# A change to a kernel

A Trainium2 kernel in Tile for eight cores. Each change is traced through the code before it is run; then its result is given, and at the end why.

## The inputs

From the reference program:

~~~python
kernel_name = 'mk_perceiver_d1_seqx_r2_31ae89'
~~~

The reference program's inputs, by name, type and shape, before any split over the cores:

~~~text
x: bfloat16 [16, 128, 512]
ctx_1024: bfloat16 [16, 2048, 512]
L0_attn_Wq_down: bfloat16 [512, 1024]
L0_attn_Wk_down: bfloat16 [512, 1024]
L0_attn_Wv_down: bfloat16 [512, 1024]
L0_attn_Wq_up_c: bfloat16 [64, 16]
L0_attn_Wq_up_e: bfloat16 [64, 16]
L0_attn_Wk_up_c: bfloat16 [64, 16]
L0_attn_Wk_up_e: bfloat16 [64, 16]
L0_attn_Wv_up: bfloat16 [64, 32]
L0_attn_Wc: bfloat16 [512, 512]
L0_ffn_Wr: bfloat16 [8, 512]
L0_ffn_A: bfloat16 [8, 64, 512]
L0_ffn_Bw: bfloat16 [8, 512, 64]
~~~

## The kernel

This version passes the check below.

~~~python
import math
import numpy as np
from concourse import mybir
A8 = ("core_a", "core_b", "hbm")
A4 = ("core_a", "core_b")
BF = mybir.dt.bfloat16
F16 = mybir.dt.float16
F32 = mybir.dt.float32
AF = mybir.ActivationFunctionType
OP = mybir.AluOpType
X = mybir.AxisListType.X
ALL = [list(range(8))]
def input_shard_spec():
    return {
        "x": (A8, None, None),
        "ctx_1024": (A8, None, None),
        "L0_attn_Wq_down": (None, A8),
        "L0_attn_Wk_down": (None, A8),
        "L0_attn_Wv_down": (None, A8),
        "L0_ffn_A": (A4, None, "hbm"),
        "L0_ffn_Bw": (A4, "hbm", None),
    }
def _rope_tables():
    inv = 1.0 / 10000.0 ** (np.arange(0, 16, 2, dtype=np.float32) / 16)
    f = np.arange(128, dtype=np.float32)[:, None] * inv[None, :]
    emb = np.concatenate([f, f], -1)
    c, s = np.cos(emb), np.sin(emb)
    s[:, 0::2] *= -1.0
    return np.concatenate([c, s], -1).astype(np.float32)
PE, ACT, DVE, POOL = "PE", "ACT", "DVE", "POOL"
class _Op:
    __slots__ = ("dur", "deps", "fn", "after", "alloc", "uses", "lag", "eng", "start", "end", "level", "n")
class _Plan:
    def __init__(self, slots):
        self.ops = []
        self.slots = {k: [0.0] * n for k, n in slots.items()}
        self.users = {}
        self.tag = {}
    def op(self, eng, dur, deps, fn, after=0.0, alloc=None, uses=(), lag=0.0):
        o = _Op()
        o.dur = eng if isinstance(eng, dict) else {eng: dur}
        o.deps, o.fn, o.after, o.uses, o.lag = list(deps), fn, after, list(uses), lag
        o.alloc = None
        if alloc:
            tag, key = alloc
            self.tag[key] = tag
            o.alloc = key
            o.uses.append(key)
        for k in o.uses:
            self.users.setdefault(k, []).append(o)
        o.start = o.end = o.eng = None
        o.n = len(self.ops)
        self.ops.append(o)
        return o
    @staticmethod
    def lat(a, b):
        if a == b:
            return 0.0 if a == PE else 0.07
        return 0.19 if a == PE else 0.14
    def run(self):
        succ = {o.n: [] for o in self.ops}
        for o in self.ops:
            for d in o.deps:
                succ[d.n].append(o)
        for o in reversed(self.ops):
            o.level = min(o.dur.values()) + o.lag + max([0.12 + q.level for q in succ[o.n]], default=0.0)
        free = {PE: 0.0, ACT: 1.4, DVE: 0.5, POOL: 4.0}
        left = list(self.ops)
        order = []
        while left:
            best = {}
            for o in left:
                if any(d.end is None for d in o.deps):
                    continue
                slot_t = 0.0
                if o.alloc:
                    sl = self.slots[self.tag[o.alloc]]
                    if not sl:
                        continue
                    slot_t = min(sl)
                pick = None
                for e, dur in o.dur.items():
                    t = max([o.after, free[e], slot_t] + [d.end + d.lag + self.lat(d.eng, e) for d in o.deps])
                    if pick is None or t + dur < pick[0] + pick[2]:
                        pick = (t, e, dur)
                t, e, dur = pick
                best.setdefault(e, []).append((t, o, dur))
            assert best, "no op can run"
            e = min(best, key=lambda k: min(c[0] for c in best[k]))
            t0 = min(c[0] for c in best[e])
            t, o, dur = max((c for c in best[e] if c[0] <= t0 + 0.1), key=lambda c: c[1].level)
            o.start, o.end, o.eng = t, t + dur, e
            free[e] = o.end
            if o.alloc:
                sl = self.slots[self.tag[o.alloc]]
                sl.remove(min(sl))
            for k in o.uses:
                if all(u.end is not None for u in self.users[k]):
                    self.slots[self.tag[k]].append(max(u.end for u in self.users[k]) + 0.1)
            left.remove(o)
            order.append(o)
        order.sort(key=lambda o: (o.start, o.n))
        return order
def kernel(tc, ins, outs):
    nc = tc.nc
    out = outs[0]
    V, S, G, T = nc.vector, nc.scalar, nc.gpsimd, nc.tensor
    ET = mybir.EngineType
    scale = 1.0 / math.sqrt(32.0)
    with (
        tc.sbuf_pool(name="const", bufs=1) as cp,
        tc.sbuf_pool(name="work", bufs=2) as wp,
        tc.sbuf_pool(name="stat", bufs=4) as st,
        tc.psum_pool(name="spp", bufs=1) as spp,
        tc.psum_pool(name="gpp", bufs=4) as gpp,
    ):
        S.preload_act_table_set("natural_log_exp_and_others")
        xs = cp.tile([128, 2, 512], BF, name="xs")
        nc.sync.dma_start(out=xs[:], in_=ins["x"].rearrange("b t d -> t b d"))
        wd = cp.tile([128, 3, 4, 128], BF, name="wd")
        for i, n in enumerate("qkv"):
            nc.sync.dma_start(out=wd[:, i], in_=ins[f"L0_attn_W{n}_down"].rearrange("(j p) h -> p j h", p=128))
        up = cp.tile([128, 3, 32], BF, name="up")
        for i, lo, n in ((0, 0, "Wq_up_c"), (0, 16, "Wq_up_e"), (1, 0, "Wk_up_c"), (1, 16, "Wk_up_e"), (2, 0, "Wv_up")):
            w = ins["L0_attn_" + n]
            nc.sync.dma_start(out=up[:, i, lo:lo + w.shape[1]],
                              in_=w[:, :].unsqueeze(0).to_broadcast([2, 64, w.shape[1]]))
        cx = [[cp.tile([128, 4, 512], BF, name=f"cx{b}{c}") for c in range(4)] for b in range(2)]
        def load_ctx(b, c):
            nc.sync.dma_start(
                out=cx[b][c][:],
                in_=ins["ctx_1024"][b, 512 * c:512 * c + 512, :].rearrange("(p a) d -> p a d", p=128),
            )
        load_ctx(0, 0)
        load_ctx(0, 1)
        load_ctx(0, 2)
        load_ctx(0, 3)
        for c in range(4):
            load_ctx(1, c)
        fa = cp.tile([128, 256], BF, name="fa")
        nc.sync.dma_start(out=fa[:], in_=ins["L0_ffn_A"].rearrange("e r h -> (e r) h"))
        fb = cp.tile([128, 2, 2, 64], BF, name="fb")
        for e in range(2):
            nc.sync.dma_start(out=fb[:, :, e, :], in_=ins["L0_ffn_Bw"][e].rearrange("(k p) r -> p k r", p=128))
        wc = cp.tile([128, 4, 512], BF, name="wc")
        nc.sync.dma_start(out=wc[:], in_=ins["L0_attn_Wc"].rearrange("(j p) d -> p j d", p=128))
        ib = cp.tile([128, 128], BF, name="ib")
        V.memset(ib[:], 0.0)
        G.affine_select(out=ib[:], in_=ib[:], compare_op=OP.not_equal, fill=1.0, base=0,
                        pattern=[[-1, 128]], channel_multiplier=1)
        upb = cp.tile([128, 3, 64], BF, name="upb")
        V.memset(upb[:], 0.0)
        ih = cp.tile([128, 128], F16, name="ih")
        V.memset(ih[:], 0.0)
        G.affine_select(out=ih[:], in_=ih[:], compare_op=OP.not_equal, fill=1.0, base=0,
                        pattern=[[-1, 128]], channel_multiplier=1)
        eps = cp.tile([128, 1], F32, name="eps")
        V.memset(eps[:], 1e-5)
        wz = cp.tile([128, 512], BF, name="wz")
        V.memset(wz[:], 0.0)
        wps = gpp.tile([128, 512], F32, name="g")
        for _ in range(11):
            T.matmul(wps[:], wz[:, 0:128], wz[:], start=True, stop=True)
        rope = cp.tile([128, 32], F32, name="rope")
        G.dma_start(out=rope[:], in_=nc.inline_tensor(_rope_tables(), name="rope_tab")[:, :])
        wr = cp.tile([8, 512], BF, name="wr")
        G.dma_start(out=wr[:], in_=ins["L0_ffn_Wr"][:, :])
        mask = cp.tile([128, 4, 128], BF, name="mask")
        G.memset(mask[:], 0.0)
        G.affine_select(out=mask[:], in_=mask[:], compare_op=OP.is_ge, fill=-1e30, base=0,
                        pattern=[[0, 4], [-1, 128]], channel_multiplier=1)
        maskT = cp.tile([128, 4, 128], BF, name="maskT")
        G.memset(maskT[:], 0.0)
        G.affine_select(out=maskT[:], in_=maskT[:], compare_op=OP.is_ge, fill=-1e30, base=0,
                        pattern=[[0, 4], [1, 128]], channel_multiplier=-1)
        noh = cp.tile([128, 8, 128], BF, name="noh")
        G.memset(noh[:], 0.0)
        G.affine_select(out=noh[:], in_=noh[:], compare_op=OP.not_equal, fill=-1.0, base=0,
                        pattern=[[-1, 8], [0, 128]], channel_multiplier=1)
        vaug = [cp.tile([128, 16, 33], F16, name=f"vaug{b}") for b in range(2)]
        mxb = [[cp.tile([128, 128], BF, name=f"mxb{b}{i}") for i in range(2)] for b in range(2)]
        for b in range(2):
            G.memset(vaug[b][:, :, 32:33], 1.0)
            for i in range(2):
                G.memset(mxb[b][i][:], 0.0)
        pl = _Plan({"g": 4, "sp": 1})
        op = pl.op
        M = {}
        HV = {DVE: 0.33, ACT: 0.48}
        C = 0.066
        def cpy(eng, dst, src):
            if eng == ACT:
                S.copy(dst, src)
            else:
                V.tensor_copy(dst, src)
        def evac(dst, key, src, deps, cost=HV):
            o = op(cost, 0, deps, None, uses=[key])
            o.fn = lambda: cpy(o.eng, dst, src())
            return o
        def ps(key, shape, dt=F32):
            M[key] = gpp.tile(shape, dt, name="g")
            return M[key]
        def layernorm(key, src, deps, fn, after=0.0, dur=0.46):
            s6 = cp.tile([128, 6], F32, name=f"s6{key}")
            mv = cp.tile([128, 2], F32, name=f"mv{key}")
            ls = cp.tile([128, 1], F32, name=f"ls{key}")
            rs = cp.tile([128, 1], F32, name=f"rs{key}")
            a = op(DVE, 0.6, deps, lambda: V.bn_stats(out=s6[:], in_=src), after=after)
            a = op(DVE, 0.08, [a], lambda: V.bn_aggr(out=mv[:], in_=s6[:]))
            a = op(ACT, 0.19, [a], lambda: S.activation(ls[:], mv[:, 1:2], AF.Ln, bias=eps[:], scale=1.0))
            a = op(ACT, 0.1, [a], lambda: S.activation(rs[:], ls[:], AF.Exp, scale=-0.5))
            return op(DVE, dur, [a], lambda: fn(mv, rs))
        def transpose4(key, dst, src, ident, dt, deps, after=0.0, cost=HV):
            def go():
                tp = ps(key, [128, 512], dt)
                for j in range(4):
                    T.transpose(tp[:, 128 * j:128 * j + 128], src(j), ident[:])
            a = op(PE, 4 * C, deps, go, after=after, alloc=("g", key))
            return evac(dst, key, lambda: M[key][:], [a], cost)
        xr = [cp.tile([128, 16, 128], F16, name=f"xr{b}") for b in range(2)]
        xr_done = [None, None]
        def prep_x(b):
            xn = cp.tile([128, 16, 32], F16, name=f"xnp{b}")
            xd = cp.tile([128, 16, 4, 32], F16, name=f"xd{b}")
            def norm(mv, rs):
                V.tensor_scalar(out=xn[:].rearrange("p (c s) i -> p c s i", s=2),
                                in0=xs[:, b].rearrange("p (c i s) -> p c s i", c=8, s=2),
                                scalar1=mv[:, 0:1], scalar2=rs[:], op0=OP.subtract, op1=OP.mult)
            nrm = layernorm(f"x{b}", xs[:, b], [], norm, after=2.7)
            res = []
            for h in range(2):
                key = f"xr{b}{h}"
                def dup(h=h):
                    V.tensor_copy(xd[:, 8 * h:8 * h + 8],
                                  xn[:, 8 * h:8 * h + 8].unsqueeze(2).to_broadcast([128, 8, 4, 32]))
                def tr(h=h, key=key):
                    tp = ps(key, [128, 8, 128], F16)
                    for k in range(8):
                        T.transpose(tp[:, k, :], xd[:, 8 * h + k].rearrange("p g i -> p (g i)"), ih[:])
                d = op(DVE, 0.34, [nrm], dup)
                t = op(PE, 8 * C, [d], tr, alloc=("g", key))
                res.append(evac(xr[b][:, 8 * h:8 * h + 8, :], key, lambda key=key: M[key][:], [t],
                                {DVE: 0.6, ACT: 0.9}))
            xr_done[b] = res
        wsend = cp.tile([128, 768], F16, name="wsend")
        wall = cp.tile([128, 8, 768], F16, name="wall")
        fsend = cp.tile([128, 512], F16, name="fsend")
        fall = cp.tile([128, 8, 512], F16, name="fall")
        wrT = cp.tile([128, 4, 8], BF, name="wrT")
        def gather(dst, src):
            with tc.collective(replica_groups=ALL, shared_outs=[dst[:]], sems=1) as cc:
                (recv,) = cc.sems
                inc = cc.remote_dma_broadcast_einops(dst[:], src[:], remote_sem=recv, repeat="R p f -> S p R f")
                cc.wait_inc(recv, inc, acquire=[dst[:]])
        def prep_weights():
            wdT = cp.tile([128, 3, 512], BF, name="wdT")
            def fill():
                for hp in range(2):
                    V.tensor_copy(upb[64 * hp:64 * hp + 64, :, 32 * hp:32 * hp + 32], up[64 * hp:64 * hp + 64])
            f = op(DVE, 0.24, [], fill, after=6.6)
            outs_ = []
            for i in range(3):
                e = transpose4(f"wdT{i}", wdT[:, i], lambda j, i=i: wd[:, i, j, :], ib, BF, [], after=4.6 + 0.75 * i)
                key = f"fold{i}"
                def fold(i=i, key=key):
                    mm = ps(key, [128, 512])
                    for j in range(4):
                        T.matmul(mm[:, 64 * j:64 * j + 64], wdT[:, i, 128 * j:128 * j + 128], upb[:, i, :],
                                 start=True, stop=True)
                m = op(PE, 0.15, [e, f], fold, alloc=("g", key))
                outs_.append(evac(wsend[:, 256 * i:256 * i + 256], key, lambda key=key: M[key][:, 0:256], [m],
                                  {DVE: 0.33, ACT: 0.27}))
            return op(POOL, 1.0, outs_, lambda: gather(wall, wsend), lag=6.0)
        def prep_ffn():
            def tr():
                tp = ps("ff", [128, 512], BF)
                for k in range(2):
                    T.transpose(tp[:, 128 * k:128 * k + 128], fa[:, 128 * k:128 * k + 128], ib[:])
                for k in range(2):
                    T.transpose(tp[:, 256 + 128 * k:384 + 128 * k], fb[:, k].rearrange("p e r -> p (e r)"), ib[:])
            def trw():
                tp = ps("wr", [128, 512], BF)
                for j in range(4):
                    T.transpose(tp[:, 8 * j:8 * j + 8], wr[:, 128 * j:128 * j + 128], ib[0:8, 0:8])
            t = op(PE, 4 * C, [], tr, after=20.0, alloc=("g", "ff"))
            e = evac(fsend[:], "ff", lambda: M["ff"][:], [t])
            t = op(PE, 0.1, [], trw, after=20.0, alloc=("g", "wr"))
            w = evac(wrT[:].rearrange("p a b -> p (a b)"), "wr", lambda: M["wr"][:, 0:32], [t], {DVE: 0.09, ACT: 0.1})
            g = op(POOL, 1.0, [e], lambda: gather(fall, fsend), lag=5.0)
            return g, w
        def xattn(b, wall_dep):
            cts = {}
            nm4 = cp.tile([128, 4], F32, name=f"nm4{b}")
            nm = cp.tile([128, 1], F32, name=f"nm{b}")
            z4 = cp.tile([128, 4], F32, name=f"z4{b}")
            z = cp.tile([128, 1], F32, name=f"z{b}")
            rz = cp.tile([128, 1], F32, name=f"rz{b}")
            P = wp.tile([128, 16, 4, 32], F16, name="P")
            x1 = cp.tile([128, 512], F32, name=f"x1{b}")
            sk, ok = f"sp{b}", f"o{b}"
            reds = []
            for c in range(4):
                def flip(c=c):
                    cts[c] = wp.tile([128, 4, 8, 32, 2], BF, name="ct", bufs=4)
                    V.transpose(cts[c][:].rearrange("p a c j s -> p (a c j s)").bitcast(F32),
                                cx[b][c][:].rearrange("p a d -> p (a d)").bitcast(F32))
                def scores(c=c):
                    if c == 0:
                        M[sk] = spp.tile([128, 4, 512], F32, name="sp")
                    for k in range(16):
                        for g in range(4):
                            r = slice(32 * g, 32 * g + 32)
                            T.matmul(M[sk][:, g, 128 * c:128 * c + 128], xr[b][r, k, :],
                                     cts[c][r, :, k // 2, :, k % 2],
                                     start=(k == 0), stop=(k == 15), tile_position=(32 * g, 0))
                def red(c=c):
                    V.tensor_reduce(out=nm4[:, c:c + 1], in_=M[sk][:, :, 128 * c:128 * c + 128],
                                    axis=mybir.AxisListType.XY, op=OP.max, negate=True)
                f = op(DVE, 1.14, [], flip, after=(7.8 if b == 0 else 14.2) + 1.6 * c)
                s = op(PE, 16 * C, [f] + xr_done[b] + ([reds[0][1]] if c else []), scores,
                       alloc=("sp", sk) if c == 0 else None, uses=[sk] if c else ())
                reds.append((op(DVE, 0.6, [s], red, uses=[sk]), s))
            n = op(DVE, 0.08, [r for r, _ in reds],
                   lambda: V.tensor_reduce(out=nm[:], in_=nm4[:], axis=X, op=OP.min))
            pvs, exps = [], []
            for c in range(4):
                def expo(c=c):
                    S.activation(P[:, 4 * c:4 * c + 4].rearrange("p a g j -> p g a j"),
                                 M[sk][:, :, 128 * c:128 * c + 128].rearrange("p g (a j) -> p g a j", j=32),
                                 AF.Exp, bias=nm[:], scale=1.0, accum_out=z4[:, c:c + 1])
                e = op(ACT, 0.66, [n], expo, uses=[sk])
                exps.append(e)
                pT = cp.tile([128, 512], F16, name=f"pT{b}{c}")
                v = transpose4(f"pT{b}{c}", pT[:], lambda a, c=c: P[:, 4 * c + a].rearrange("p g j -> p (g j)"),
                               ih, F16, [e])
                def pv(c=c, pT=pT):
                    if c == 0:
                        ps(ok, [128, 512])
                    for a in range(4):
                        T.matmul(M[ok][:], pT[:, 128 * a:128 * a + 128], cx[b][c][:, a, :],
                                 start=(c == 0 and a == 0), stop=(c == 3 and a == 3))
                pvs.append(op(PE, 16 * C, [v] + pvs[-1:], pv, alloc=("g", ok) if c == 0 else None,
                              uses=[ok] if c else ()))
            d = op(DVE, 0.08, exps, lambda: V.tensor_reduce(out=z[:], in_=z4[:], axis=X, op=OP.add))
            d = op(DVE, 0.08, [d], lambda: V.reciprocal(rz[:], z[:]))
            d = op(DVE, 0.66, [d, pvs[-1]],
                   lambda: V.scalar_tensor_tensor(out=x1[:], in0=M[ok][:], scalar=rz[:], in1=xs[:, b],
                                                  op0=OP.mult, op1=OP.add), uses=[ok])
            return x1, d
        def ln_T(key, src, deps):
            xn = cp.tile([128, 512], F16, name=f"xn{key}")
            xT = cp.tile([128, 512], F16, name=f"xT{key}")
            a = layernorm(key, src[:], deps, lambda mv, rs: V.tensor_scalar(
                out=xn[:], in0=src[:], scalar1=mv[:, 0:1], scalar2=rs[:], op0=OP.subtract, op1=OP.mult))
            t = transpose4("T" + key, xT[:], lambda j: xn[:, 128 * j:128 * j + 128], ih, F16, [a])
            return xn, a, xT, t
        def tail(b, x1, x1d, wall_dep, ffn_dep, wr_dep):
            xn, _, x1T, x1Td = ln_T(f"a{b}", x1, [x1d])
            qk, vd = [], None
            cb = rope[:, 0:16].unsqueeze(1).to_broadcast([128, 16, 16])
            for i in (0, 1, 2):
                key = f"proj{b}{i}"
                def proj(i=i, key=key):
                    mm = ps(key, [128, 512])
                    for j in range(4):
                        T.matmul(mm[:], x1T[:, 128 * j:128 * j + 128],
                                 wall[:, :, 256 * i + 64 * j:256 * i + 64 * j + 64], start=(j == 0), stop=(j == 3))
                p = op(PE, 16 * C, [x1Td, wall_dep], proj, alloc=("g", key))
                m3 = lambda key=key: M[key][:].rearrange("p (h d) -> p h d", d=32)
                if i == 2:
                    vd = evac(vaug[b][:, :, 0:32], key, m3, [p], {ACT: 0.48, DVE: 0.6})
                    continue
                q = cp.tile([128, 16, 32], F16, name=f"q{b}{i}")
                t1 = cp.tile([128, 16, 16], F16, name=f"t1{b}{i}")
                t2 = cp.tile([128, 16, 16], F16, name=f"t2{b}{i}")
                c = evac(q[:, :, 0:16], key, lambda m3=m3: m3()[:, :, 0:16], [p], {ACT: 0.27})
                def rot(m3=m3, q=q, t1=t1, t2=t2):
                    V.tensor_tensor(out=t1[:], in0=m3()[:, :, 16:32], in1=cb, op=OP.mult)
                    for par in range(2):
                        sb_ = rope[:, 16 + par:32:2].unsqueeze(1).to_broadcast([128, 16, 8])
                        V.tensor_tensor(out=t2[:, :, par::2], in0=m3()[:, :, 17 - par:32:2], in1=sb_, op=OP.mult)
                    V.tensor_tensor(out=q[:, :, 16:32], in0=t1[:], in1=t2[:], op=OP.add)
                r = op(DVE, 1.07, [p], rot, uses=[key])
                qT = cp.tile([128, 512], F16, name=f"qT{b}{i}")
                t = transpose4(f"qT{b}{i}", qT[:], lambda j, q=q: q[:, 4 * j:4 * j + 4, :].rearrange("p h d -> p (h d)"),
                               ih, F16, [c, r])
                qk.append((qT, t))
            (qT, qd), (kT, kd) = qk
            yn = cp.tile([128, 4, 4, 32], F16, name=f"yn{b}")
            yds = []
            for gp in range(2):
                mxs = []
                for gi in range(2):
                    g = 2 * gp + gi
                    key = f"s{b}{g}"
                    r = slice(32 * g, 32 * g + 32)
                    def srow(g=g, key=key, r=r):
                        mm = ps(key, [128, 4, 128])
                        T.matmul(mm[:].rearrange("p a b -> p (a b)"), ib[:], mask[:].rearrange("p a b -> p (a b)"),
                                 start=True, stop=False)
                        for bb in range(4):
                            T.matmul(mm[:, bb, :], qT[r, 128 * bb:128 * bb + 128], kT[r, 128 * bb:128 * bb + 128],
                                     start=False, stop=(bb == 3), tile_position=(32 * g, 0))
                    s = op(PE, 8 * C, [qd, kd], srow, alloc=("g", key))
                    mxs.append(op(DVE, 0.6, [s], lambda gi=gi, gp=gp, key=key: V.tensor_reduce(
                        out=mxb[b][gp][:, 4 * gi:4 * gi + 4], in_=M[key][:], axis=X, op=OP.max), uses=[key]))
                key = f"mx{b}{gp}"
                mxT = cp.tile([128, 128], BF, name=f"mxT{b}{gp}")
                def mtr(gp=gp, key=key):
                    T.transpose(ps(key, [128, 128], BF)[:], mxb[b][gp][:], ib[:])
                t = op(PE, C, mxs, mtr, alloc=("g", key))
                mt = evac(mxT[:], key, lambda key=key: M[key][:], [t], {DVE: 0.13, ACT: 0.16})
                es, pTs = [], []
                for gi in range(2):
                    g = 2 * gp + gi
                    key = f"st{b}{g}"
                    r = slice(32 * g, 32 * g + 32)
                    pT = cp.tile([128, 4, 128], F16, name=f"pt2{b}{g}")
                    def scol(g=g, gi=gi, key=key, r=r, mxT=mxT):
                        mm = ps(key, [128, 4, 128])
                        T.matmul(mm[:].rearrange("p a b -> p (a b)"), ib[:], maskT[:].rearrange("p a b -> p (a b)"),
                                 start=True, stop=False)
                        for bb in range(4):
                            T.matmul(mm[:, bb, :], kT[r, 128 * bb:128 * bb + 128], qT[r, 128 * bb:128 * bb + 128],
                                     start=False, stop=False, tile_position=(32 * g, 0))
                        for bb in range(4):
                            T.matmul(mm[:, bb, :], noh[:, 4 * gi + bb, :], mxT[:], start=False, stop=(bb == 3))
                    s = op(PE, 12 * C, [mt], scol, alloc=("g", key))
                    es.append(op(ACT, 0.57, [s], lambda key=key, pT=pT: S.activation(
                        pT[:], M[key][:], AF.Exp, scale=scale), uses=[key]))
                    pTs.append(pT)
                key = f"yp{b}{gp}"
                def pv(gp=gp, key=key, pTs=pTs):
                    yp = ps(key, [128, 2, 4, 33])
                    for gi in range(2):
                        for bb in range(4):
                            T.matmul(yp[:, gi, bb, :], pTs[gi][:, bb, :], vaug[b][:, 4 * bb + 2 * gp + gi, :],
                                     start=True, stop=True)
                p = op(PE, 8 * 0.06, es + [vd], pv, alloc=("g", key))
                rz = cp.tile([128, 2, 4, 1], F32, name=f"rzy{b}{gp}")
                def ynorm(gp=gp, key=key, rz=rz):
                    yp = M[key]
                    V.reciprocal(rz[:], yp[:, :, :, 32:33])
                    V.tensor_tensor(out=yn[:, :, 2 * gp:2 * gp + 2, :].rearrange("p b g d -> p g b d"),
                                    in0=yp[:, :, :, 0:32], in1=rz[:].to_broadcast([128, 2, 4, 32]), op=OP.mult)
                yds.append(op(DVE, 0.55, [p], ynorm, uses=[key]))
            yT = cp.tile([128, 512], F16, name=f"yT{b}")
            yTd = transpose4(f"yT{b}", yT[:], lambda j: yn[:, j].rearrange("p g d -> p (g d)"), ih, F16, yds)
            x2 = cp.tile([128, 512], F32, name=f"x2{b}")
            ck = f"c{b}"
            def cproj():
                mm = ps(ck, [128, 512])
                for j in range(4):
                    T.matmul(mm[:], yT[:, 128 * j:128 * j + 128], wc[:, j, :], start=(j == 0), stop=(j == 3))
            c = op(PE, 16 * C, [yTd], cproj, alloc=("g", ck))
            x2d = op(DVE, 0.6, [c], lambda: V.tensor_tensor(out=x2[:], in0=M[ck][:], in1=x1[:], op=OP.add), uses=[ck])
            xn2, xn2d, x2T, x2Td = ln_T(f"f{b}", x2, [x2d])
            r2 = cp.tile([128, 512], F32, name=f"r2{b}")
            r2d = op(POOL, 1.1, [xn2d, x2d], lambda: G.tensor_tensor(out=r2[:], in0=x2[:], in1=xn2[:], op=OP.add))
            gc = cp.tile([128, 4], F32, name=f"gc{b}")
            m8 = cp.tile([128, 8], F32, name=f"m8{b}")
            ge = cp.tile([128, 8], F32, name=f"ge{b}")
            ex = cp.tile([128, 8], F32, name=f"ex{b}")
            gs = cp.tile([128, 8], F32, name=f"gs{b}")
            gz = cp.tile([128, 1], F32, name=f"gz{b}")
            gr = cp.tile([128, 1], F32, name=f"gr{b}")
            lk = f"lg{b}"
            def logits():
                lg = ps(lk, [128, 8])
                for j in range(4):
                    T.matmul(lg[:], x2T[:, 128 * j:128 * j + 1].to_broadcast([128, 128]), wrT[:, j, :],
                             start=(j == 0), stop=(j == 3))
            def top():
                V.max(out=m8[:], in_=M[lk][:])
                V.tensor_scalar(out=ge[:], in0=M[lk][:], scalar1=m8[:, 0:1], scalar2=None, op0=OP.subtract)
            def gates():
                V.scalar_tensor_tensor(out=gs[:], in0=M[lk][:], scalar=m8[:, 1:2], in1=ex[:], op0=OP.is_ge,
                                       op1=OP.mult, accum_out=gz[:])
                V.reciprocal(gr[:], gz[:])
                for hp in range(2):
                    r = slice(64 * hp, 64 * hp + 64)
                    V.tensor_scalar(out=gc[r, :], in0=gs[r, hp::2], scalar1=gr[r, :], scalar2=None, op0=OP.mult)
            l = op(PE, 0.15, [x2Td, wr_dep], logits, alloc=("g", lk))
            l = op(DVE, 0.3, [l], top, uses=[lk])
            l = op(ACT, 0.19, [l], lambda: S.activation(ex[:], ge[:], AF.Exp))
            gd = op(DVE, 0.7, [l], gates, uses=[lk])
            mk = f"mid{b}"
            def midp():
                mid = ps(mk, [128, 4, 128])
                for c in range(4):
                    for j in range(4):
                        T.matmul(mid[:, c, :], fall[:, 2 * c + j // 2, 128 * (j % 2):128 + 128 * (j % 2)],
                                 x2T[:, 128 * j:128 * j + 128], start=(j == 0), stop=(j == 3))
            m = op(PE, 16 * C, [x2Td, ffn_dep], midp, alloc=("g", mk))
            mg = cp.tile([128, 4, 128], F16, name=f"mg{b}")
            md = op(DVE, 0.6, [m, gd], lambda: V.tensor_tensor(
                out=mg[:], in0=M[mk][:], in1=gc[:].unsqueeze(2).to_broadcast([128, 4, 128]), op=OP.mult), uses=[mk])
            fk = f"fo{b}"
            def outp():
                fo = ps(fk, [128, 2, 256])
                for c in range(4):
                    T.matmul(fo[:], mg[:, c, :], fall[:, 2 * c:2 * c + 2, 256:512], start=(c == 0), stop=(c == 3))
            f = op(PE, 16 * C, [md], outp, alloc=("g", fk))
            res = cp.tile([128, 512], BF, name=f"res{b}")
            rd = op(DVE, 0.6, [f, r2d], lambda: V.tensor_tensor(
                out=res[:], in0=M[fk][:].rearrange("p a b -> p (a b)"), in1=r2[:], op=OP.add), uses=[fk])
            ob = cp.tile([128, 8, 512], BF, name=f"ob{b}")
            def send():
                gather(ob, res)
                nc.sync.dma_start(out=out.rearrange("(r b) t d -> b t r d", b=2)[b], in_=ob[:])
            op(POOL, 1.0, [rd], send, lag=8.0)
        prep_x(0)
        wall_dep = prep_weights()
        prep_x(1)
        xa = [xattn(b, wall_dep) for b in range(2)]
        ffn_dep, wr_dep = prep_ffn()
        for b in range(2):
            tail(b, *xa[b], wall_dep, ffn_dep, wr_dep)
        with tc.manual_schedule(engines={ET.PE, ET.Activation, ET.DVE}):
            for o in pl.run():
                o.fn()
~~~

## The check

Each version is built for the chip and then run in the instruction-level simulator with its race detector on. The run must end, and the outputs must be finite and agree with the reference within bounds. A version can fail by a data race, a semaphore race, a deadlock, NaN or inf, wrong values, a read of memory that it has not written, or a refusal by the build. The simulator fills memory that was never written with NaN and refuses most reads of bytes that still belong to an earlier tile. Tile gives a tile its slot at its first write; tiles of one tag take their slots in the order in which the code first writes them, while other ready work may be reordered; a deadlock over slots is found when the kernel is built. The race detector takes semaphore waits and drains, with what follows from them, as order. Queue order serves between TensorE's matmuls and transposes, except in the row-tile case below; on another engine it does not order a compute instruction's write after an earlier compute instruction's read, whatever the distance. It also counts as data races, when nothing orders them, two engines on one PSUM bank and 32-partition quadrant, reads included; two matmuls from different row tiles of one tiling mode into one bank and quadrant; and two Pool instructions in which different Q7 cores both read or both write the same 16 partitions, the cores being counted from each operand's start partition. A wait on an engine's compute instruction covers its earlier compute instructions. Most reads of SBUF or PSUM bytes last written under another tensor's name are refused, padding included.

## Change 1, to the kernel above

~~~diff
--- before.py
+++ after.py
@@ -29,26 +29,29 @@
     return np.concatenate([c, s], -1).astype(np.float32)
 PE, ACT, DVE, POOL = "PE", "ACT", "DVE", "POOL"
 class _Op:
-    __slots__ = ("dur", "deps", "fn", "after", "alloc", "uses", "lag", "eng", "start", "end", "level", "n")
+    __slots__ = ("dur", "deps", "fn", "after", "alloc", "uses", "lag", "eng", "start", "end", "level", "n", "bias")
 class _Plan:
     def __init__(self, slots):
         self.ops = []
-        self.slots = {k: [0.0] * n for k, n in slots.items()}
+        self.count = slots
+        self.bias = 0.0
         self.users = {}
         self.tag = {}
     def op(self, eng, dur, deps, fn, after=0.0, alloc=None, uses=(), lag=0.0):
         o = _Op()
         o.dur = eng if isinstance(eng, dict) else {eng: dur}
         o.deps, o.fn, o.after, o.uses, o.lag = list(deps), fn, after, list(uses), lag
-        o.alloc = None
+        o.alloc = []
         if alloc:
-            tag, key = alloc
-            self.tag[key] = tag
-            o.alloc = key
-            o.uses.append(key)
+            tag, keys = alloc
+            for key in [keys] if isinstance(keys, str) else keys:
+                self.tag[key] = tag
+                o.alloc.append(key)
+                o.uses.append(key)
         for k in o.uses:
             self.users.setdefault(k, []).append(o)
         o.start = o.end = o.eng = None
+        o.bias = self.bias
         o.n = len(self.ops)
         self.ops.append(o)
         return o
@@ -57,7 +60,12 @@
         if a == b:
             return 0.0 if a == PE else 0.07
         return 0.19 if a == PE else 0.14
-    def run(self):
+    def best(self, gains):
+        return min((self.run(g) for g in gains), key=lambda r: r[0])
+    def run(self, gain):
+        self.slots = {k: [0.0] * n for k, n in self.count.items()}
+        for o in self.ops:
+            o.start = o.end = o.eng = None
         succ = {o.n: [] for o in self.ops}
         for o in self.ops:
             for d in o.deps:
@@ -74,10 +82,10 @@
                     continue
                 slot_t = 0.0
                 if o.alloc:
-                    sl = self.slots[self.tag[o.alloc]]
-                    if not sl:
+                    sl = self.slots[self.tag[o.alloc[0]]]
+                    if len(sl) < len(o.alloc):
                         continue
-                    slot_t = min(sl)
+                    slot_t = sorted(sl)[len(o.alloc) - 1]
                 pick = None
                 for e, dur in o.dur.items():
                     t = max([o.after, free[e], slot_t] + [d.end + d.lag + self.lat(d.eng, e) for d in o.deps])
@@ -88,11 +96,11 @@
             assert best, "no op can run"
             e = min(best, key=lambda k: min(c[0] for c in best[k]))
             t0 = min(c[0] for c in best[e])
-            t, o, dur = max((c for c in best[e] if c[0] <= t0 + 0.1), key=lambda c: c[1].level)
+            t, o, dur = max((c for c in best[e] if c[0] <= t0 + 0.1), key=lambda c: c[1].level + gain * c[1].bias)
             o.start, o.end, o.eng = t, t + dur, e
             free[e] = o.end
-            if o.alloc:
-                sl = self.slots[self.tag[o.alloc]]
+            for k in o.alloc:
+                sl = self.slots[self.tag[k]]
                 sl.remove(min(sl))
             for k in o.uses:
                 if all(u.end is not None for u in self.users[k]):
@@ -100,7 +108,7 @@
             left.remove(o)
             order.append(o)
         order.sort(key=lambda o: (o.start, o.n))
-        return order
+        return max(o.end + o.lag for o in order), [(o, o.eng, o.start) for o in order]
 def kernel(tc, ins, outs):
     nc = tc.nc
     out = outs[0]
@@ -114,17 +122,17 @@
         tc.psum_pool(name="spp", bufs=1) as spp,
         tc.psum_pool(name="gpp", bufs=4) as gpp,
     ):
+        up = cp.tile([128, 3, 32], BF, name="up")
+        for i, lo, n in ((0, 0, "Wq_up_c"), (0, 16, "Wq_up_e"), (1, 0, "Wk_up_c"), (1, 16, "Wk_up_e"), (2, 0, "Wv_up")):
+            w = ins["L0_attn_" + n]
+            nc.scalar.dma_start(out=up[:, i, lo:lo + w.shape[1]],
+                              in_=w[:, :].unsqueeze(0).to_broadcast([2, 64, w.shape[1]]))
         S.preload_act_table_set("natural_log_exp_and_others")
         xs = cp.tile([128, 2, 512], BF, name="xs")
         nc.sync.dma_start(out=xs[:], in_=ins["x"].rearrange("b t d -> t b d"))
         wd = cp.tile([128, 3, 4, 128], BF, name="wd")
         for i, n in enumerate("qkv"):
             nc.sync.dma_start(out=wd[:, i], in_=ins[f"L0_attn_W{n}_down"].rearrange("(j p) h -> p j h", p=128))
-        up = cp.tile([128, 3, 32], BF, name="up")
-        for i, lo, n in ((0, 0, "Wq_up_c"), (0, 16, "Wq_up_e"), (1, 0, "Wk_up_c"), (1, 16, "Wk_up_e"), (2, 0, "Wv_up")):
-            w = ins["L0_attn_" + n]
-            nc.sync.dma_start(out=up[:, i, lo:lo + w.shape[1]],
-                              in_=w[:, :].unsqueeze(0).to_broadcast([2, 64, w.shape[1]]))
         cx = [[cp.tile([128, 4, 512], BF, name=f"cx{b}{c}") for c in range(4)] for b in range(2)]
         def load_ctx(b, c):
             nc.sync.dma_start(
@@ -169,14 +177,11 @@
         G.memset(mask[:], 0.0)
         G.affine_select(out=mask[:], in_=mask[:], compare_op=OP.is_ge, fill=-1e30, base=0,
                         pattern=[[0, 4], [-1, 128]], channel_multiplier=1)
-        maskT = cp.tile([128, 4, 128], BF, name="maskT")
-        G.memset(maskT[:], 0.0)
-        G.affine_select(out=maskT[:], in_=maskT[:], compare_op=OP.is_ge, fill=-1e30, base=0,
-                        pattern=[[0, 4], [1, 128]], channel_multiplier=-1)
-        noh = cp.tile([128, 8, 128], BF, name="noh")
+        noh = cp.tile([128, 4, 128], BF, name="noh")
         G.memset(noh[:], 0.0)
-        G.affine_select(out=noh[:], in_=noh[:], compare_op=OP.not_equal, fill=-1.0, base=0,
-                        pattern=[[-1, 8], [0, 128]], channel_multiplier=1)
+        for g in range(4):
+            G.affine_select(out=noh[:], in_=noh[:], compare_op=OP.not_equal, fill=-1.0, base=-32 * g,
+                            pattern=[[-1, 4], [0, 128]], channel_multiplier=1)
         vaug = [cp.tile([128, 16, 33], F16, name=f"vaug{b}") for b in range(2)]
         mxb = [[cp.tile([128, 128], BF, name=f"mxb{b}{i}") for i in range(2)] for b in range(2)]
         for b in range(2):
@@ -389,46 +394,50 @@
             yn = cp.tile([128, 4, 4, 32], F16, name=f"yn{b}")
             yds = []
             for gp in range(2):
+                gs2 = (2 * gp, 2 * gp + 1)
+                sk = [f"s{b}{g}" for g in gs2]
+                tk = [f"st{b}{g}" for g in gs2]
+                rows = [slice(32 * g, 32 * g + 32) for g in gs2]
+                mxT = cp.tile([128, 128], BF, name=f"mxT{b}{gp}")
+                pTs = [cp.tile([128, 4, 128], F16, name=f"pt2{b}{g}") for g in gs2]
+                def srow(sk=sk, rows=rows):
+                    mm = [ps(k, [128, 4, 128]) for k in sk]
+                    for m in mm:
+                        T.matmul(m[:].rearrange("p a b -> p (a b)"), ib[:], mask[:].rearrange("p a b -> p (a b)"),
+                                 start=True, stop=False)
+                    for bb in range(4):
+                        c = slice(128 * bb, 128 * bb + 128)
+                        for m, r in zip(mm, rows):
+                            T.matmul(m[:, bb, :], qT[r, c], kT[r, c], start=False, stop=(bb == 3),
+                                     tile_position=(r.start, 0))
+                s = op(PE, 12 * C, [qd, kd], srow, alloc=("g", sk))
                 mxs = []
                 for gi in range(2):
-                    g = 2 * gp + gi
-                    key = f"s{b}{g}"
-                    r = slice(32 * g, 32 * g + 32)
-                    def srow(g=g, key=key, r=r):
-                        mm = ps(key, [128, 4, 128])
-                        T.matmul(mm[:].rearrange("p a b -> p (a b)"), ib[:], mask[:].rearrange("p a b -> p (a b)"),
-                                 start=True, stop=False)
-                        for bb in range(4):
-                            T.matmul(mm[:, bb, :], qT[r, 128 * bb:128 * bb + 128], kT[r, 128 * bb:128 * bb + 128],
-                                     start=False, stop=(bb == 3), tile_position=(32 * g, 0))
-                    s = op(PE, 8 * C, [qd, kd], srow, alloc=("g", key))
-                    mxs.append(op(DVE, 0.6, [s], lambda gi=gi, gp=gp, key=key: V.tensor_reduce(
-                        out=mxb[b][gp][:, 4 * gi:4 * gi + 4], in_=M[key][:], axis=X, op=OP.max), uses=[key]))
+                    mxs.append(op(DVE, 0.6, [s], lambda gp=gp, k=sk[gi], p=32 * gs2[gi]: V.tensor_reduce(
+                        out=mxb[b][gp][:, p:p + 4], in_=M[k][:], axis=X, op=OP.max), uses=[sk[gi]]))
                 key = f"mx{b}{gp}"
-                mxT = cp.tile([128, 128], BF, name=f"mxT{b}{gp}")
                 def mtr(gp=gp, key=key):
                     T.transpose(ps(key, [128, 128], BF)[:], mxb[b][gp][:], ib[:])
                 t = op(PE, C, mxs, mtr, alloc=("g", key))
                 mt = evac(mxT[:], key, lambda key=key: M[key][:], [t], {DVE: 0.13, ACT: 0.16})
-                es, pTs = [], []
+                def scol(tk=tk, rows=rows, mxT=mxT):
+                    mm = [ps(k, [128, 4, 128]) for k in tk]
+                    for bb in range(4):
+                        c = slice(128 * bb, 128 * bb + 128)
+                        for m, r in zip(mm, rows):
+                            T.matmul(m[:, bb, :], kT[r, c], qT[r, c], start=True, stop=False,
+                                     tile_position=(r.start, 0))
+                        for m, r in zip(mm, rows):
+                            T.matmul(m[:, bb, :], noh[r, bb, :], mxT[r, :], start=False, stop=True,
+                                     tile_position=(r.start, 0))
+                s = op(PE, 8 * C, [mt], scol, alloc=("g", tk))
+                es = []
                 for gi in range(2):
-                    g = 2 * gp + gi
-                    key = f"st{b}{g}"
-                    r = slice(32 * g, 32 * g + 32)
-                    pT = cp.tile([128, 4, 128], F16, name=f"pt2{b}{g}")
-                    def scol(g=g, gi=gi, key=key, r=r, mxT=mxT):
-                        mm = ps(key, [128, 4, 128])
-                        T.matmul(mm[:].rearrange("p a b -> p (a b)"), ib[:], maskT[:].rearrange("p a b -> p (a b)"),
-                                 start=True, stop=False)
-                        for bb in range(4):
-                            T.matmul(mm[:, bb, :], kT[r, 128 * bb:128 * bb + 128], qT[r, 128 * bb:128 * bb + 128],
-                                     start=False, stop=False, tile_position=(32 * g, 0))
-                        for bb in range(4):
-                            T.matmul(mm[:, bb, :], noh[:, 4 * gi + bb, :], mxT[:], start=False, stop=(bb == 3))
-                    s = op(PE, 12 * C, [mt], scol, alloc=("g", key))
-                    es.append(op(ACT, 0.57, [s], lambda key=key, pT=pT: S.activation(
-                        pT[:], M[key][:], AF.Exp, scale=scale), uses=[key]))
-                    pTs.append(pT)
+                    e = op(ACT, 0.57, [s], lambda k=tk[gi], pT=pTs[gi]: S.activation(
+                        pT[:], M[k][:], AF.Exp, scale=scale), uses=[tk[gi]])
+                    es.append(op(POOL, 0.6, [e], lambda pT=pTs[gi]: G.affine_select(
+                        out=pT[:], in_=pT[:], compare_op=OP.is_ge, fill=0.0, base=0,
+                        pattern=[[0, 4], [1, 128]], channel_multiplier=-1)))
                 key = f"yp{b}{gp}"
                 def pv(gp=gp, key=key, pTs=pTs):
                     yp = ps(key, [128, 2, 4, 33])
@@ -512,10 +521,17 @@
         prep_x(0)
         wall_dep = prep_weights()
         prep_x(1)
-        xa = [xattn(b, wall_dep) for b in range(2)]
+        xa = []
+        for b in range(2):
+            pl.bias = 1.0 - b
+            xa.append(xattn(b, wall_dep))
+        pl.bias = 0.0
         ffn_dep, wr_dep = prep_ffn()
         for b in range(2):
+            pl.bias = 1.0 - b
             tail(b, *xa[b], wall_dep, ffn_dep, wr_dep)
-        with tc.manual_schedule(engines={ET.PE, ET.Activation, ET.DVE}):
-            for o in pl.run():
+        _, order = pl.best([0.0, 2.0, 4.0, 6.0, 8.0, 12.0, 16.0, 24.0])
+        with tc.manual_schedule(engines={ET.PE, ET.Activation, ET.DVE, ET.Pool}):
+            for o, eng, _ in order:
+                o.eng = eng
                 o.fn()
~~~

### Trace

1. The hunks in order.
- `_Op`/`_Plan`: a `bias` field; `alloc` becomes a list of keys; slots are rebuilt in each `run(gain)`; `best` takes the shortest of eight runs.
- `up`: its five loads move to `nc.scalar`, ahead of the table preload.
- Constants: `maskT` goes; `noh` becomes `[128, 4, 128]`, filled by four selects.
- Tail attention: `srow` and `scol` each handle two heads' groups and take two `g` slots; the maxima move to columns 32g..32g+3 of `mxb`; the causal mask on the transposed side becomes a Pool `affine_select` on `pT` after the exp.
- End: biases 1 and 0 per batch, and Pool joins `manual_schedule`.

2. Planner state. Does a later trial run spoil the chosen one? `run` resets `o.start = o.end = o.eng = None` and `self.slots`, and it returns tuples `(o, o.eng, o.start)`. The emission loop sets `o.eng = eng` before `o.fn()`, and `evac` reads `o.eng` only inside its lambda. The chosen engines are therefore the ones used.

3. Slots with a pair. `len(sl) < len(o.alloc)` skips the op when fewer than two of four are available, `slot_t = sorted(sl)[1]` takes the later of the two smallest, and two `sl.remove(min(sl))` remove exactly these. A key gets its slot back only when all its users have ended. For `s00`, the users are `srow` and one reduce; for `st00`, `scol` and one exp.
Can a pair starve into `no op can run`? A slot can be held for long by `o0` or `o1`, across its four `pv` ops. With both held, two of four remain; the `pT` transposes need one, and every other short key is freed by readers that allocate nothing. When the short keys drain, two slots are free, enough for `srow`. No circular hold appears.

4. Emission order. PE starts never decrease, and a slot returns at the users' end plus 0.1, so sorting by start puts each reader before the next occupant's first write. `ps` makes both tiles in key order. `srow` writes `mm[0]` then `mm[1]`, and `scol` does the same at bb = 0. All four engines follow one list in which every dependency starts earlier, so their queues cannot form a cycle with the slots.

5. Pool in that list. Does a waiting `gather` hold a Pool op that it needs itself? `gather(wall, wsend)` needs three evacuations by DVE or ACT; `gather(fall, fsend)` needs one; `send` needs `res`. All of these start earlier in the list. A `pT` select queued behind a gather is delayed, but the gather's arrival depends on the peers' same gather, and every core runs the same order. For the second batch, selects behind the first `send` wait only for peers that reach the same `send`. How `manual_schedule` places a collective's own instructions is not printed; no printed dependency runs backwards.

6. `up` on the ACT queue. The five writes fill columns 0–15, 16–31 of planes 0 and 1 and 0–31 of plane 2, as before. The Trainium skill's DMA page makes ACT an HWDGE issuer like SP, and these loads neither cast nor accumulate. `fill` reads the tile on DVE, and Tile tracks that read.

7. `noh`. The select value is p − 32g − bb, with bb from the pattern `[[-1, 4], [0, 128]]`. For g = 0, rows 0..3 receive −1 at bb = 0..3; for g = 2, rows 64..67; for g = 3, rows 96..99. Other places keep what the previous pass held. Every pass is in place over all 128 partitions from partition 0, so each core keeps to its own 16 partitions. Tile orders the read and write of successive passes.

8. Maxima. gp = 0 writes columns 0–3 and 32–35 of `mxb[b][0]`; gp = 1 writes 64–67 and 96–99 of `mxb[b][1]`. The remaining columns are zero from `G.memset(mxb[b][i][:], 0.0)`. After the transpose, row 32g+bb of `mxT` holds the row maxima over keys of block bb, by query. No unwritten byte is read.

9. `srow` flags. The mask matmul has `start=True` over the whole bank of each tile; four 128-column matmuls then add onto set bits. The interleaved head's writes go to another bank. Rows 0–31 write bank A only and rows 32–63 bank B only, so no two row tiles meet in one bank. The first matmul there is a full-array one, a different tiling mode. Before a bank passes to another tile, its DVE or ACT reader ends, and that gives a wait.

10. `scol` flags. Now each bb begins with `start=True`. Does bb = 1 clear what bb = 0 still accumulates? For bb = 0 the order is scores into A and B, then `noh` into A and B with `start=False, stop=True`. Only then does bb = 1 start. The Trainium skill's PSUM page says `first_mm` clears the bits of the bank but not its data, so the finished columns 0–127 survive. For bb = 2 and 3 the same holds; all 512 columns are written before the exp. Within each bank both matmuls have the same tile row, `r.start`.

11. Operands of the second matmul. `noh[r, bb, :]` is `[32, 128]` and `mxT[r, :]` is `[32, 128]`, both starting at 32g, matching `tile_position=(r.start, 0)`. The product is −mxT[32g+bb, query] for every key, because 31 of the 32 `noh` rows are zero and the `mxT` values there are finite. Is the right head subtracted? `mxT` row 32g+bb comes from `mm[:, bb, :]` of head-group g. It is.

12. The late mask. `pT` is [key, bb, query]; the select's value is query − key, kept where ≥ 0, and 0.0 elsewhere. That is the causal condition of the old `maskT`, whose `channel_multiplier=-1` and pattern matched. The row sum comes from the ones column of `vaug` in `pv`, which reads `pT` after the select through `es`. Numerator and denominator therefore both omit future keys. The bf16 rounding of the maximum is the same for all keys of a query and cancels.

13. Overflow before the select. The maximum covers causal keys only, so a future key can exceed it, and `pT` is F16. Does exp reach inf? That needs a scaled excess of about 11.1, as exp(11.09) is 65504. Queries and keys come from layer-normalised rows; with unit-size queries and keys, scaled scores have spread about 1 and the largest excess is near 8 to 9, about 3000 to 8000. The weight scale is not printed. An inf would be replaced by `fill=0.0` rather than multiplied, but it would exist on the way. This remains a possibility only.

14. Pool operands and space. `pT` is in SBUF, written by ACT and then by Pool in place at partition 0; no PSUM operand reaches GpSimd. `r2` also starts at partition 0, so its cores match. `maskT` is gone and `noh` halves, so SBUF shrinks; no reader of `maskT` remains in the changed tail.

15. Closures. The lambdas bind `k`, `p`, `gp` and `pT` as defaults; `scol` binds `tk`, `rows` and `mxT`; `qT` and `kT` are final in each call of `tail`. The slice `c` is local to its function.

16. Weighing. The riskiest new access is the repeated `start=True` into one bank in `scol`; it closes on the `noh` matmul with `start=False, stop=True` issued before the next block. The remaining doubts are F16 overflow of future keys and the collectives under Pool's manual order, neither shown to fail. The forecast is a pass.

Verdict before the run: it passes the check (chance of passing: 80 in 100).

### Result

The version produced NaN or inf.

~~~text
concourse.bass_interp.WorkerFailure: Worker process crashed during simulation: 2 (exit code 1), 3 (exit code 1), 5 (exit code 1), 6 (exit code 1), 7 (exit code 1), 8 (exit code 1)
Worker 2 raised bass_rust.NonfiniteError: pt200_266 has 821 nonfinite elements, 1.25274658203125%
(The other workers' errors are in this exception's `raised`, and on stderr.)
~~~

## Trying a fix

Step 13: the 821 nonfinite elements of `pt200_266` are 1.2527% of its 128·4·128 = 65536, batch 0, group 0, where F16 exp exceeds 65504 ahead of `affine_select`. A bound on the score before exp serves all groups and keeps the late mask.

~~~diff
--- before.py
+++ after.py
@@ -434,5 +434,7 @@
                 es = []
                 for gi in range(2):
-                    e = op(ACT, 0.57, [s], lambda k=tk[gi], pT=pTs[gi]: S.activation(
+                    cl = op(DVE, 0.6, [s], lambda k=tk[gi]: V.tensor_scalar(
+                        out=M[k][:], in0=M[k][:], scalar1=32.0, scalar2=None, op0=OP.min), uses=[tk[gi]])
+                    e = op(ACT, 0.57, [cl], lambda k=tk[gi], pT=pTs[gi]: S.activation(
                         pT[:], M[k][:], AF.Exp, scale=scale), uses=[tk[gi]])
                     es.append(op(POOL, 0.6, [e], lambda pT=pTs[gi]: G.affine_select(
~~~

The raw score is held to 32, so exp receives at most 32/sqrt(32), about 5.66, and gives about 287, finite in F16. Kept keys lie near or below zero and stay untouched. The clamp writes fp32 PSUM in place, between PE and ACT, and is a registered user of the slot. No space is added. The remaining risk is a fault that the early crash hid, mainly Pool's manual order with the collectives or the new banks' timing. Chance of passing: 82 in 100.

The patched version passed the check.

The run confirms that the clamp removes the nonfinite values and that no second fault that this check can see was hidden; the patched version was not run on a chip. It cures the fault: no exp in `pT` can pass F16's range, whatever the scores. The late Pool mask stays. The values that the clamp bounds are those that the select discards, so it changes the intermediate tile and not what `pv` reads. Given up is the direct step from `scol` to the exp: each of the eight head-group tiles now waits for one more DVE pass over its bank.

## Why change 1 failed

The message and the code together give the rule: the simulator refuses a nonfinite value among the elements that an `affine_select` reads, even if that instruction would replace it, as the in-place select does here. Before the change the `maskT` matmul in `scol` gave future keys about −1e30, so their exp was 0. `mxT` covers causal keys only, so it never bounded the others.

On a chip only the checker objects, as far as the printed code shows: the select replaces those places with 0.0 before `pv` reads `pT`; that run is not run.

The trace in hindsight. Step 13 reached the place and set it aside. It assumed "unit-size queries and keys" and a largest excess "near 8 to 9", while admitting that the weight scale is not printed. Normalised rows pass through `wall` before they become queries and keys, and no later line normalises those, so nothing caps the excess. For query 0 only the score of key 0 is subtracted. The input magnitudes were not printed, so the overflow was an open risk, not the small one that 80 expresses.

Step 5 is also wrong that a select behind a gather is held until its arrival: `cc.wait_inc` by default executes nothing and holds no engine; this core's later accesses to the acquired buffer wait. Its conclusion of no deadlock agrees with the patched version, which keeps Pool in `manual_schedule` with the selects in its list. Steps 10 and 11 are sound.

To carry over. When a causal mask moves from before an exp to after it, check whether the subtracted maximum still covers every score being exponentiated. If it covers only the kept ones, nothing bounds the masked ones in an F16 output, and this check refuses an inf that the masking select reads, even when that select overwrites it in place.
